# A change to a kernel

A Trainium2 kernel in raw Bass. Each change is traced through the code before it is run; then its result is given, and at the end why.

## The inputs

From the reference program:

~~~python
kernel_name = 'mk_flamingo_gated_d1_seqx_r4_9f9e9b'
~~~

The reference program's inputs, by name, type and shape:

~~~text
x: float32 [4, 1024, 256]
ctx_1024: float32 [4, 154, 256]
g_xattn: float32 [1]
g_ffn: float32 [1]
L0_xattn_Wq: float32 [256, 256]
L0_xattn_bq: float32 [256]
L0_xattn_Wk: float32 [256, 256]
L0_xattn_bk: float32 [256]
L0_xattn_Wv: float32 [256, 256]
L0_xattn_bv: float32 [256]
L0_xattn_Wo: float32 [256, 256]
L0_xattn_bo: float32 [256]
L0_ffn_W1: float32 [256, 1024]
L0_ffn_b1: float32 [1024]
L0_ffn_A1: float32 [3, 256, 8]
L0_ffn_B1: float32 [3, 8, 1024]
L0_ffn_R1: float32 [256, 3]
L0_ffn_W2: float32 [1024, 256]
L0_ffn_b2: float32 [256]
L0_ffn_A2: float32 [3, 1024, 8]
L0_ffn_B2: float32 [3, 8, 256]
L0_ffn_R2: float32 [1024, 3]
~~~

## The kernel

This version passes the check below. Parts that the changes do not touch are left out, as marked.

~~~python
from contextlib import ExitStack
import numpy as np
import concourse.bass as bass
from concourse import mybir
F32 = mybir.dt.float32
F32R = mybir.dt.float32r
ACT = mybir.ActivationFunctionType
ALU = mybir.AluOpType
AX = mybir.AxisListType
B, T, E, S, H = 4, 1024, 256, 154, 16
D = E // H
HID, NE, R = 1024, 3, 8
P = 128
CH = 512
UB = T // CH
TT = CH // P
FT = E // P
HT = HID // P
NG = H // 2
NQ = H // 4
SR = S - P
ZC = 28
NL = NE * R
W2N = E + ZC
HR = 64
KM = 6
LR = 96
EPS = 1e-5
DSEL = 16
class Count:
    def __init__(self, sem, per):
        self.sem, self.per = sem, per
    def at(self, n, k=None):
        return self.per * n + (self.per if k is None else k)
def build(nc, x, ctx_in, wq, wkv, wo, w1, w2, a1, lora, tables, turns, out):
    with ExitStack() as stack:
        def sb(name, shape, dt=F32):
            return stack.enter_context(nc.sbuf_tensor(name, shape, dt))
        def count(name, per):
            return Count(stack.enter_context(nc.semaphore(name)), per)
# ... lines 41 to 43 left out
        xT_hi = sb("xT_hi", [P, FT, CH], F32R)
        xT_lo = sb("xT_lo", [P, FT, CH], F32R)
# ... lines 46 to 50 left out
        qT = sb("qT", [P, NG, CH], F32R)
# ... lines 52 to 64 left out
        a1_sb = sb("a1_sb", [P, FT, 32])
# ... lines 66 to 68 left out
        km = sb("km", [P, NG, 2, S], F32R)
        kr = sb("kr", [P, 2, 5 * P], F32R)
# ... lines 71 to 85 left out
        half = sb("half", [P, TT])
# ... lines 87 to 100 left out
        def cols(n):
            nonlocal o
            o += n
            return tab[:, o - n:o]
        cos_k = cols(2 * D).rearrange("p (a r) -> p a r", a=2)
        sin_k = cols(2 * D).rearrange("p (a r) -> p a r", a=2)
        bk_b, bv_b, bo_b = cols(E), cols(E), cols(E)
        g_b, mask, bq_c = cols(2), cols(2), cols(2)
        psX = stack.enter_context(nc.psum_tensor("psX", [P, 4, CH], F32))
        psF = stack.enter_context(nc.psum_tensor("psF", [P, 3, CH], F32))
        psO = stack.enter_context(nc.psum_tensor("psO", [P, CH], F32))
        def pv_bank(g):
            return psF[:, g // 2, :] if g % 2 else psO[:, :]
        def hidden_bank(d, m):
            if d is LAST:
                return (psX[:, 0, :], psX[:, 1, :], psF[:, 0, :], psF[:, 1, :],
                        psF[:, 2, :], psX[:, 2, :], psX[:, 3, :], psX[:, 0, :])[m]
            return psF[:, (m + 1) % 3, :]
        def out_bank(d, k):
            if d is LAST:
                return (psX[:, 1, :], psF[:, 0, :], psF[:, 1, :], psF[:, 2, :])[k]
            if d is LAST - 1 and k == 3:
                return psX[:, 2, :]
            return psF[:, F_OF_K[k], :]
        x_loaded = count("x_loaded", 16)
# ... lines 126 to 145 left out
        x2T_ps, x2T_hi_s, x2T_lo_s = count("x2T_ps", FT), count("x2T_hi_s", FT), count("x2T_lo_s", FT)
# ... lines 147 to 150 left out
        max_ps, max_red = count("max_ps", TT * NG // 2), count("max_red", TT * NG // 2)
        maxT_ps = count("maxT_ps", 2)
        maxT_s, max_rows = ([count(f"{n}{f}", per) for f in range(2)] for n, per in (("maxT_s", 1), ("max_rows", 32)))
        sc_ps, sc_exp = count("sc_ps", 10), count("sc_exp", 10)
# ... lines 155 to 158 left out
        z1_ps, g1_v, g1_e = count("z1_ps", 1), count("g1_v", 9), count("g1_e", 1)
# ... lines 160 to 185 left out
        def low_args(n):
            hi, lo = halves[n]
            if n in ("lora1", "lora2"):
                return dict(out=lo, in0=staged[n][64:LR, :], in1=hi[64:LR, :].bitcast(F32), op=ALU.subtract)
            return dict(out=lo, in0=staged[n], in1=hi.bitcast(F32), op=ALU.subtract)
        def q_dst(t, s):
            return qT[2 * t + s::8, :, :].bitcast(F32)
        block = stack.enter_context(nc.Block())
        @block.sync
        def _(sp):
            sp.dma_start(x_ln[:, :, :], x_d[0, 0]).then_inc(x_loaded.sem, 16)
            def stage(n, src):
                sp.dma_start(staged[n], src).then_inc(w_loaded[n].sem, 16)
# ... lines 199 to 205 left out
            stage("wo", wo)
            sp.dma_start(a1_sb[:, :, :], a1.rearrange("p (f z) -> p f z", f=FT)).then_inc(a1_loaded.sem, 16)
            stage("lora1", lora[:, 0:HID])
            stage("lora2", lora[:, HID:HID + E])
            def rows_of_queries(c):
                for s in range(2):
                    sp.wait_ge(q_hi.sem, q_hi.at(c, s + 1))
                    sp.dma_start(q_dst(0, s), probs[:, 4 + s, :]).then_inc(q_rows.sem, 16)
                sp.dma_start(qT[KM::HR, :, :].bitcast(F32), zero[:, :].bitcast(F32)).then_inc(q_rows.sem, 16)
                for s in range(2):
                    sp.wait_ge(q_lo.sem, q_lo.at(c, s + 1))
                    sp.dma_start(q_dst(1, s), probs[:, s, :]).then_inc(q_rows.sem, 16)
            def rows_of_maxima(c):
                for f in range(2):
                    sp.wait_ge(maxT_s[f].sem, maxT_s[f].at(c))
                    for hh in range(2):
                        sp.dma_start(qT[HR * hh + KM:HR * hh + KM + 1, 4 * f:4 * f + 4, :].bitcast(F32),
                                     max_f[4 * hh:4 * hh + 4, f, :].bitcast(F32)).then_inc(max_rows[f].sem, 16)
            sp.wait_ge(q_zero.sem, 1)
            rows_of_queries(0)
# ... lines 226 to 235 left out
        def _(pool):
            nc.gpsimd.memset(ident_0, 0.0).then_inc(const_p.sem, 1)
            pool.wait_ge(const_p.sem, 1)
            nc.gpsimd.affine_select(out=ident_0, in_=ident_0, compare_op=ALU.not_equal, fill=1.0,
                                    base=0, pattern=[[-1, P]], channel_multiplier=1).then_inc(const_p.sem, 1)
            nc.gpsimd.memset(half[:, :], -0.5).then_inc(const_p.sem, 1)
            nc.gpsimd.memset(eps[:, :], EPS)
            nc.gpsimd.memset(zs[:, :, :].bitcast(F32), 0.0).then_inc(const_p.sem, 1)
# ... lines 244 to 246 left out
            def rstd(which, agg, eps_s, out_s, c):
                pool.wait_ge(agg.sem, agg.at(c))
                nc.gpsimd.tensor_tensor(ln_v[:, which, :], ln_m[:, which, :, 1], eps[:, :], ALU.add)
                nc.gpsimd.tensor_scalar(ln_n[:, which, :], ln_m[:, which, :, 0], -1.0, None,
                                        ALU.mult).then_inc(eps_s.sem, 1)
                pool.wait_ge(eps_s.sem, eps_s.at(c))
                nc.gpsimd.tensor_tensor(ln_r[:, which, :], ln_v[:, which, :], half[:, :],
                                        ALU.pow).then_inc(out_s.sem, 1)
                pool.wait_ge(out_s.sem, out_s.at(c, 1))
                nc.gpsimd.tensor_tensor(ln_b[:, which, :], ln_n[:, which, :], ln_r[:, which, :],
                                        ALU.mult).then_inc(out_s.sem, 1)
            def residual_base(b, u):
                pool.wait_ge(x1_loaded[u].sem, x1_loaded[u].at(b))
                for k in range(TT):
                    ins = nc.gpsimd.tensor_tensor(x1[:, u, k], x1[:, u, k], bo_b, ALU.add)
                ins.then_inc(xb_ready.sem, 1)
            def stage_low(n):
                pool.wait_ge(w_hi[n].sem, 1)
                nc.gpsimd.tensor_tensor(**low_args(n)).then_inc(w_lo[n].sem, 1)
            def step(b, u, first=False, last=False):
                c = 2 * b + u
                if not first:
# ... lines 269 to 280 left out
            nc.gpsimd.memset(zero[:, :].bitcast(F32), 0.0)
            nc.gpsimd.memset(qT[:, :, :].bitcast(F32), 0.0).then_inc(q_zero.sem, 1)
            stage_low("w1")
            pool.wait_ge(gbo_ready.sem, 1)
# ... lines 285 to 293 left out
        def _(act):
            def copy(out_ap, in_ap, **kw):
                return nc.scalar.activation(out_ap, in_ap, ACT.Copy, **kw)
            def stage_high(n):
                act.wait_ge(w_loaded[n].sem, 16)
                copy(halves[n][0], staged[n]).then_inc(w_hi[n].sem, 1)
            def heads_high(c, f2):
                act.wait_ge(o_back.sem, o_back.at(c, f2 + 1))
                copy(oT_hi[:, f2, :], o_t[:, f2, 1, :]).then_inc(o_hi.sem, 1)
            def store(b, u, e):
                act.wait_ge(y_out.sem, y_out.at(e))
                act.dma_start(out_d[b, u], x1[:, u]).then_inc(stored.sem, 16)
            def load(b, u, c):
                act.wait_ge(ln1_out.sem, ln1_out.at(c - 1))
                if u:
                    act.wait_ge(k_split.sem, k_split.at(b))
                act.dma_start(x_ln[:, :, :], x_d[b, u]).then_inc(x_loaded.sem, 16)
            def reload(b, u, c, full):
                if full:
                    act.wait_ge(stored.sem, stored.at(c - 2))
                else:
                    n = "wo" if u else "lora1"
                    act.wait_ge(w_lo[n].sem, 1)
                act.dma_start(x1[:, u], x_d[b, u]).then_inc(x1_loaded[u].sem, 16)
            def load_ctx(b, c):
                act.wait_ge(ln1_out.sem, ln1_out.at(c + 1))
                act.dma_start(ctx_sb[:, 0, :], ctx_in[b, 0:P]).then_inc(ctx_loaded.sem, 16)
                act.dma_start(ctx_sb[0:SR, 1, :], ctx_in[b, P:S]).then_inc(ctx_loaded.sem, 16)
            def xT_high(c):
                act.wait_ge(xT_ps.sem, xT_ps.at(c, 1))
                copy(xT_hi[:, 0, :], psF[:, 1, :]).then_inc(xT_hi_a.sem, 1)
            def x2T_high(d, bank=2):
                for f in range(FT):
                    act.wait_ge(x2T_ps.sem, x2T_ps.at(d, f + 1))
                    copy(xT_hi[:, f, :], psX[:, bank + f, :]).then_inc(x2T_hi_s.sem, 1)
            def ctx_copy(b):
                act.wait_ge(ctxT_ps.sem, ctxT_ps.at(b))
                copy(ctxT[:, :, :], psF[:, CTX_BANK[b > 0], 0:2 * S].rearrange("p (f s) -> p f s", f=FT)).then_inc(ctxT_s.sem, 1)
            def normalise(which, src, c, rstd, done, free, tiles=range(TT)):
                act.wait_ge(rstd.sem, rstd.at(c))
                if free is not None:
                    act.wait_ge(free[0].sem, free[0].at(free[1]))
                for k in tiles:
                    nc.scalar.activation(xn[:, k, :], src[:, k, :], ACT.Identity, bias=ln_b[:, which, k:k + 1],
                                         scale=ln_r[:, which, k:k + 1]).then_inc(done.sem, 1)
            def key_operands(b):
                act.wait_ge(km_ps.sem, km_ps.at(b, 2))
                for hh in range(2):
                    copy(km[:, 4:8, hh, 0:P], psX[:, 3, :].rearrange("p (g s) -> p g s", g=4),
                         scale=mask[:, hh:hh + 1]).then_inc(km_a.sem, 1)
                act.wait_ge(km_ps.sem, km_ps.at(b, 3))
                rest = psO[:, 0:NG * 32].rearrange("p (g s) -> p g s", g=NG)[:, :, 0:SR]
# ... lines 346 to 351 left out
            def q_high(c, first):
                if not first:
                    act.wait_ge(pv_ps.sem, pv_ps.at(c - 1))
                for s in range(2):
                    act.wait_ge(q_rot.sem, q_rot.at(c, s + 1))
                    copy(qh[:, s, :], q_c[:, s, :]).then_inc(q_hi.sem, 1)
                for s in range(2):
                    act.wait_ge(q_hi.sem, q_hi.at(c, s + 1))
                    if first and s == 0:
                        act.wait_ge(q_zero.sem, 1)
                    act.dma_start(q_dst(2, s), probs[:, 4 + s, :]).then_inc(q_rows.sem, 16)
            def relu(d, m):
                act.wait_ge(w1_ps.sem, w1_ps.at(d, m + 1))
                nc.scalar.activation(h_hi[:, m, :], hidden_bank(d, m), ACT.Relu).then_inc(w1_hi_s.sem, 1)
            def maxima_copy(c):
                act.wait_ge(maxT_ps.sem, maxT_ps.at(c, 1))
                copy(max_f[:, 0, :], psO[0:H // 2, :], scale=-1.0).then_inc(maxT_s[0].sem, 1)
            def gate2_exp(e, pr):
                act.wait_ge(g2_v.sem, g2_v.at(e, 8 * pr + 2))
                nc.scalar.activation(zex[:, 2 * pr:2 * pr + 2], zsh[:, 2 * pr:2 * pr + 2],
                                     ACT.Exp).then_inc(g2_e.sem, 1)
            def gate2_copy(e, pr):
                act.wait_ge(z2T_ps.sem, z2T_ps.at(e, pr + 1))
                copy(zT[:, 256 * pr:256 * pr + 256], psO[0:LR, 0:256]).then_inc(z2T_s.sem, 1)
            def gate1_exp(d):
                act.wait_ge(g1_v.sem, g1_v.at(d, 3))
                nc.scalar.activation(zex[:, :, :], zsh[:, :, :], ACT.Exp).then_inc(g1_e.sem, 1)
            def gate1_copy(d):
                act.wait_ge(z1T_ps.sem, z1T_ps.at(d))
                copy(zT[:, :], psO[0:LR, :]).then_inc(z1T_s.sem, 1)
            def step(b, u, first=False, second=False, last=False):
# ... lines 383 to 429 left out
                for i, (kind, n) in enumerate(SCORE_STEPS):
                    act.wait_ge(sc_ps.sem, sc_ps.at(c, i + 1))
                    if kind == "rest":
                        dst = probs_r[:, n:n + 2, :]
                    else:
                        dst = probs[:, n % 8:n % 8 + 2, :]
                        if n >= 8:
                            act.wait_ge(pv_ps.sem, pv_ps.at(c, n // 4 - 1))
                    nc.scalar.activation(dst, psX[:, 2 * (i % 2):2 * (i % 2) + 2, :], ACT.Exp).then_inc(sc_exp.sem, 1)
                    if i == 2 and not last:
                        xT_high(c + 1)
                    if i == 4 and not last and u == 1:
                        ctx_copy(b + 1)
                heads_high(c, 0)
                if last:
# ... lines 445 to 480 left out
        def _(dve):
            V = nc.vector
            def tile_stats(which, src, stat, tiles):
                for k in tiles:
                    V.bn_stats(ln_s[:, which, k, :], src[:, k, :]).then_inc(stat.sem, 1)
            def aggregate(which, c, stat, agg):
                dve.wait_ge(stat.sem, stat.at(c))
                V.memset(pace[:, :], 0.0)
                for k in range(TT):
                    V.bn_aggr(ln_m[:, which, k, :], ln_s[:, which, k, :]).then_inc(agg.sem, 1)
            def ln1_stats(c):
                dve.wait_ge(x_loaded.sem, x_loaded.at(c))
                tile_stats(0, x_ln, ln1_stat, range(TT))
                aggregate(0, c, ln1_stat, ln1_agg)
            def normalise2(d, u):
                dve.wait_ge(ln2_rstd.sem, ln2_rstd.at(d, 1))
                if d is not LAST:
                    dve.wait_ge(xT_ps.sem, xT_ps.at(d + 1))
                for k in (2, 3):
                    V.tensor_scalar(xn[:, k, :], x1[:, u, k, :], ln_m[:, 1, k, 0:1], ln_r[:, 1, k:k + 1],
                                    ALU.subtract, ALU.mult).then_inc(ln2_out_v.sem, 1)
            def gates_shift(v, n, i, K):
                nk = K.stop - K.start
                V.tensor_reduce(zmax[:, K], zc[:, K, NL:NL + NE], AX.X, ALU.max).then_inc(v.sem, 1)
                dve.wait_ge(v.sem, v.at(n, i + 1))
                V.tensor_tensor(zsh[:, K], zc[:, K, NL:NL + NE],
                                zmax[:, K].unsqueeze(2).to_broadcast([P, nk, NE]), ALU.subtract).then_inc(v.sem, 1)
# ... lines 508 to 528 left out
            def residual(d, u):
                for j in range(2):
                    dve.wait_ge(wo_ps.sem, wo_ps.at(d, j + 1))
                    if j == 0:
                        dve.wait_ge(xb_ready.sem, xb_ready.at(d))
                    V.scalar_tensor_tensor(out=x1[:, u, 2 * j:2 * j + 2, :],
                                           in0=psX[:, j, :].rearrange("p (k e) -> p k e", k=2),
                                           scalar=gate[:, 0:1], in1=x1[:, u, 2 * j:2 * j + 2, :],
                                           op0=ALU.mult, op1=ALU.add).then_inc(x1_s.sem, 1)
            def xT_split(c):
                dve.wait_ge(xT_ps.sem, xT_ps.at(c))
                V.tensor_copy(xT_hi[:, 1, :], psF[:, 2, :]).then_inc(xT_hi_v.sem, 1)
                for f, hi_s in enumerate((xT_hi_a, xT_hi_v)):
                    dve.wait_ge(hi_s.sem, hi_s.at(c))
                    V.tensor_tensor(xT_lo[:, f, :], psF[:, 1 + f, :], xT_hi[:, f, :].bitcast(F32),
                                    ALU.subtract).then_inc(xT_lo_s.sem, 1)
            def x2T_low(d, bank=2):
                for f in range(FT):
                    dve.wait_ge(x2T_hi_s.sem, x2T_hi_s.at(d, f + 1))
                    V.tensor_tensor(xT_lo[:, f, :], psX[:, bank + f, :], xT_hi[:, f, :].bitcast(F32),
                                    ALU.subtract).then_inc(x2T_lo_s.sem, 1)
            def q_products(c, u):
                dve.wait_ge(turn_loaded.sem, turn_loaded.at(u))
                for s in range(2):
                    dve.wait_ge(q_ps.sem, q_ps.at(c, s + 1))
                    for dst, w in ((q_c, s), (q_s, 1 - s)):
                        V.scalar_tensor_tensor(out=dst[:, w, :], in0=psX[:, s, :], scalar=bq_c[:, s:s + 1],
                                               in1=turn[:, u, w ^ s, :], op0=ALU.add, op1=ALU.mult).then_inc(q_prod.sem, 1)
            def q_turn(c):
                dve.wait_ge(q_prod.sem, q_prod.at(c))
                for s, op in enumerate((ALU.subtract, ALU.add)):
                    V.tensor_tensor(q_c[:, s, :], q_c[:, s, :], q_s[:, s, :], op).then_inc(q_rot.sem, 1)
            def q_low(c, parts=range(2)):
                for s in parts:
                    dve.wait_ge(q_hi.sem, q_hi.at(c, s + 1))
                    V.tensor_tensor(ql[:, s, :], q_c[:, s, :], qh[:, s, :].bitcast(F32), ALU.subtract).then_inc(q_lo.sem, 1)
            def values_bias(b):
                dve.wait_ge(v_ps.sem, v_ps.at(b))
                V.tensor_tensor(v_sb[:, :, 0:D], psF[:, 2, 0:E].rearrange("p (h d) -> p h d", d=D),
                                bv_b.rearrange("p (h d) -> p h d", d=D), ALU.add).then_inc(v_evac.sem, 1)
                for j in range(4):
                    q = slice(32 * j, 32 * j + SR)
                    V.tensor_tensor(vr_sb[q, :, 32 * j:32 * j + D],
                                    psF[q, 2, E:2 * E].rearrange("p (g j d) -> p g j d", j=4, d=D)[:, :, j, :],
                                    bv_b[q, :].rearrange("p (g j d) -> p g j d", j=4, d=D)[:, :, j, :],
                                    ALU.add).then_inc(v_evac.sem, 1)
            def keys_bias(b):
                dve.wait_ge(k_ps.sem, k_ps.at(b))
                V.tensor_tensor(k_ev[:, 0, :], psF[:, 2, 0:E], bk_b, ALU.add).then_inc(k_evac.sem, 1)
                V.tensor_tensor(k_ev[0:SR, 1, :], psF[0:SR, 2, E:2 * E], bk_b[0:SR, :], ALU.add).then_inc(k_evac.sem, 1)
# ... lines 579 to 596 left out
            def key_operands(b):
                dve.wait_ge(km_ps.sem, km_ps.at(b, 1))
                for hh in range(2):
                    V.tensor_scalar(km[:, 0:4, hh, 0:P], psX[:, 2, :].rearrange("p (g s) -> p g s", g=4),
                                    mask[:, hh:hh + 1], None, ALU.mult).then_inc(km_v.sem, 1)
                dve.wait_ge(km_a.sem, km_a.at(b))
                rest = psO[:, 0:NG * 32].rearrange("p (g s) -> p g s", g=NG)[:, :, 0:SR]
                for hh in range(2):
                    V.tensor_scalar(km[:, :, hh, P:S], rest, mask[:, hh:hh + 1], None, ALU.mult).then_inc(km_v.sem, 1)
            def h_low(d, m):
                dve.wait_ge(w1_hi_s.sem, w1_hi_s.at(d, m + 1))
                V.scalar_tensor_tensor(out=h_lo[:, m, :], in0=hidden_bank(d, m), scalar=0.0,
                                       in1=h_hi[:, m, :].bitcast(F32), op0=ALU.max,
                                       op1=ALU.subtract).then_inc(w1_lo_s.sem, 1)
            def reduce_max(c, i):
                half, k, j = i // 8, i % 8 // 2, i % 2
                dve.wait_ge(max_ps.sem, max_ps.at(c, i + 1))
                V.tensor_reduce(max_t[:, k, half, :].rearrange("p (h g) -> p g h", h=2)[:, 2 * j:2 * j + 2, :],
                                psX[:, 2 * j:2 * j + 2, 0:2 * S].rearrange("p g (h s) -> p g h s", h=2),
                                AX.X, ALU.max).then_inc(max_red.sem, 1)
            def copy_z2(d, k):
                n = (2, 3, 1, 4)[k] if d is LAST - 1 else (1, 2, 4, 3)[k] if d is LAST else k + 1
                dve.wait_ge(w2_ps.sem, w2_ps.at(d, n))
                z = psX[:, 2, 0:ZC] if d is LAST and k == 3 else out_bank(d, k)[:, E:W2N]
                V.tensor_copy(zc[:, k, 0:ZC], z).then_inc(g2_c.sem, 1)
            def gates2(d, pr):
                dve.wait_ge(g2_c.sem, g2_c.at(d, 3 if d is LAST - 1 and pr == 0 else 2 * pr + 2))
                K = slice(2 * pr, 2 * pr + 2)
                gates_shift(g2_v, d, 8 * pr, K)
                gates_weigh(g2_v, g2_e, d, 8 * pr, K, g2_e.at(d, pr + 1))
            def finish(d, u, k):
                dve.wait_ge(y_ps.sem, y_ps.at(d, k + 1))
                V.scalar_tensor_tensor(out=x1[:, u, k, :], in0=out_bank(d, k)[:, 0:E], scalar=gate[:, 1:2],
                                       in1=x1[:, u, k, :], op0=ALU.mult, op1=ALU.add).then_inc(y_out.sem, 1)
            def head_blocks(c, g):
                dve.wait_ge(pv_ps.sem, pv_ps.at(c, 2 if g < 2 else 4))
                V.transpose(heads_t[:, g, :, :].rearrange("p c r -> p (c r)"), pv_bank(g)).then_inc(pv_t.sem, 1)
            def head_norm(c, f2):
                G2 = slice(2 * f2, 2 * f2 + 2)
                hv = heads_t[:, G2, :, :]
                packed = heads_t[:, 2 * f2, :, :].rearrange("p c (g d) -> p g c d", g=2)
                dve.wait_ge(pv_t.sem, pv_t.at(c, 2 * f2 + 2))
                V.reciprocal(den[:, G2, :], hv[:, :, :, DSEL]).then_inc(den_inv.sem, 1)
                dve.wait_ge(den_inv.sem, den_inv.at(c, f2 + 1))
                V.tensor_tensor(packed, hv[:, :, :, 0:D], den[:, G2, :].unsqueeze(3).to_broadcast([P, 2, 16, D]),
                                ALU.mult).then_inc(o_norm.sem, 1)
            def head_back(c, f2):
                dve.wait_ge(o_norm.sem, o_norm.at(c, f2 + 1))
                V.transpose(o_t[:, f2, 1, :], o_t[:, f2, 0, :]).then_inc(o_back.sem, 1)
            def head_low(c, f2):
                dve.wait_ge(o_hi.sem, o_hi.at(c, f2 + 1))
                V.tensor_tensor(oT_lo[:, f2, :], o_t[:, f2, 1, :], oT_hi[:, f2, :].bitcast(F32),
                                ALU.subtract).then_inc(o_lo.sem, 1)
            def gates1_shift(d):
                dve.wait_ge(z1_ps.sem, z1_ps.at(d))
                z = psX[:, 3, 0:P]
                V.transpose(zc[:, :, :].rearrange("p k z -> p (k z)"), z).then_inc(g1_v.sem, 1)
                dve.wait_ge(g1_v.sem, g1_v.at(d, 1))
                gates_shift(g1_v, d, 1, slice(0, TT))
            def gates1_weigh(d):
                gates_weigh(g1_v, g1_e, d, 1, slice(0, TT), g1_e.at(d))
            def ln2_stats(d, u):
                dve.wait_ge(x1_s.sem, x1_s.at(d))
                tile_stats(1, x1[:, u], ln2_stat, range(TT))
                aggregate(1, d, ln2_stat, ln2_agg)
            def step(b, u, first=False, second=False, last=False):
# ... lines 663 to 718 left out
                if first:
                    for i in range(16):
                        reduce_max(c, i)
                        if i == 5:
                            ln1_stats(c + 1)
                else:
                    gates1_shift(d)
                    if full:
                        finish(e, u, 2)
                    gates1_weigh(d)
                    reduce_max(c, 0)
                    if full:
                        finish(e, u, 3)
                    reduce_max(c, 1)
                    for m in range(HT):
                        if m < HT - 1:
                            reduce_max(c, 2 * m + 2)
                        h_low(d, m)
                        if m < HT - 1:
                            reduce_max(c, 2 * m + 3)
                dve.wait_ge(maxT_ps.sem, maxT_ps.at(c))
                V.tensor_scalar(max_f[:, 1, :], psO[0:H // 2, :], -1.0, None, ALU.mult).then_inc(maxT_s[1].sem, 1)
                if not last:
                    xT_split(c + 1)
                if first:
                    dve.wait_ge(w_lo["w2a"].sem, 1)
# ... lines 745 to 757 left out
            V.memset(ks[:, :, :, :].bitcast(F32), 0.0).then_inc(const_v.sem, 1)
            V.memset(kr[:, :, :].bitcast(F32), 0.0).then_inc(const_v.sem, 1)
            V.memset(v_sb[:, :, :], 0.0).then_inc(const_v.sem, 1)
            V.memset(vr_sb[:, :, :], 0.0).then_inc(const_v.sem, 1)
# ... lines 762 to 814 left out
        def _(pe):
            mm = nc.tensor.matmul
            ident = ident_r[:, :].bitcast(F32)
            def tokens(k):
                return slice(P * k, P * k + P)
            def transpose_x(c, banks, src_s, ps):
                pe.wait_ge(src_s.sem, src_s.at(c))
                for f in range(FT):
                    for k in range(TT):
                        ins = nc.tensor.transpose(banks[:, f, tokens(k)], xn[:, k, P * f:P * f + P], ident)
                    ins.then_inc(ps.sem, 1)
            def transpose_x2(d, bank=2):
                for n, k in enumerate((0, 2, 1, 3)):
                    done = ln2_out_v if k >= 2 else ln2_out_a
                    pe.wait_ge(done.sem, done.at(d, k % 2 + 1))
                    for f in range(FT):
                        ins = nc.tensor.transpose(psX[:, bank + f, tokens(k)], xn[:, k, P * f:P * f + P], ident)
                        if n == TT - 1:
                            ins.then_inc(x2T_ps.sem, 1)
            def ctx_transposed(b, src):
                pe.wait_ge(ctx_loaded.sem, ctx_loaded.at(b))
                if src is ctx_sb:
                    pe.wait_ge(xT_lo_s.sem, xT_lo_s.at(2 * b))
                bank = CTX_BANK[b > 0]
                for f in range(FT):
                    nc.tensor.transpose(psF[:, bank, S * f:S * f + P], src[:, 0, P * f:P * f + P], ident)
                    ins = nc.tensor.transpose(psF[:, bank, S * f + P:S * f + S], src[0:SR, 1, P * f:P * f + P],
                                              ident[0:SR, 0:SR])
                ins.then_inc(ctxT_ps.sem, 1)
            def project_q(c, first):
# ... lines 845 to 847 left out
                if first:
                    pe.wait_ge(w_lo["wq"].sem, 1)
                for s in range(2):
                    n = 0
                    for a, w in ((xT_hi, wq_hi), (xT_lo, wq_hi), (xT_hi, wq_lo)):
                        for f in range(FT):
                            ins = mm(psX[:, s, :], w[:, f, P * s:P * s + P], a[:, f, :], start=n == 0, stop=n == 5)
                            n += 1
                    ins.then_inc(q_ps.sem, 1)
            def project_out(d, c, second):
                if c is not None:
                    pe.wait_ge(q_prod.sem, q_prod.at(c))
                if second:
                    pe.wait_ge(w_lo["wo"].sem, 1)
                pe.wait_ge(o_hi.sem, o_hi.at(d))
                pe.wait_ge(o_lo.sem, o_lo.at(d))
                for k in range(TT):
                    o_ps = psX[:, k // 2, E * (k % 2):E * (k % 2) + E]
                    n = 0
                    for a, w in ((oT_hi, wo_hi), (oT_lo, wo_hi), (oT_hi, wo_lo)):
                        for f in range(2):
                            ins = mm(o_ps, a[:, f, tokens(k)], w[:, f, :], start=n == 0, stop=n == 5)
                            n += 1
                    if k % 2:
                        ins.then_inc(wo_ps.sem, 1)
            def project_k(b):
                pe.wait_ge(ctxT_s.sem, ctxT_s.at(b))
                for o, n, rows in ((0, P, slice(0, P)), (E, SR, slice(P, S))):
                    for f in range(FT):
                        ins = mm(psF[0:n, 2, o:o + E], ctxT[:, f, rows], wkv_sb[:, f, 0:E], start=f == 0, stop=f == FT - 1)
                ins.then_inc(k_ps.sem, 1)
            def project_v(b):
                pe.wait_ge(k_evac.sem, k_evac.at(b))
                for f in range(FT):
                    mm(psF[:, 2, 0:E], ctxT[:, f, 0:P], wkv_sb[:, f, E:2 * E], start=f == 0, stop=f == FT - 1)
                for f in range(FT):
                    for j in range(4):
                        ins = mm(psF[32 * j:32 * j + SR, 2, E:2 * E], ctxT[:, f, P:S], wkv_sb[:, f, E:2 * E],
                                 start=f == 0, stop=f == FT - 1)
                ins.then_inc(v_ps.sem, 1)
            def router1(d, second=False):
                pe.wait_ge(x2T_hi_s.sem, x2T_hi_s.at(d))
                pe.wait_ge(x2T_lo_s.sem, x2T_lo_s.at(d))
                if second:
                    pe.wait_ge(a1_loaded.sem, 16)
                    for n in ("w1", "w2a", "w2b", "lora1", "lora2"):
                        pe.wait_ge(w_lo[n].sem, 1)
                    pe.wait_ge(pv_t.sem, pv_t.at(d))
                n = 0
                for a in (xT_hi, xT_lo):
                    for f in range(FT):
                        for k in range(TT):
                            z = psX[32 * k:32 * k + 32, 3, 0:P]
                            ins = mm(z, a1_sb[:, f, :], a[:, f, tokens(k)].bitcast(F32), start=n == 0, stop=n == 3)
                        n += 1
                ins.then_inc(z1_ps.sem, 1)
            def lora1_operand(d):
                pe.wait_ge(g1_v.sem, g1_v.at(d))
                o_ps = psO[0:LR, :].rearrange("r (j k p) -> r k j p", j=4, k=TT)
                for k in range(TT):
                    ins = nc.tensor.transpose(o_ps[:, k].bitcast(F32R), zs[:, k, :], ident_r[:, :])
                ins.then_inc(z1T_ps.sem, 1)
            def hidden_main(d, m, second=False, parts=(0, 1)):
                if d is LAST:
                    if 2 <= m < 6:
                        pe.wait_ge(y_out.sem, y_out.at(d - 1, m - 1))
                    elif m == 6:
                        pe.wait_ge(g1_v.sem, g1_v.at(d, 1))
                    elif m == 7:
                        pe.wait_ge(w1_lo_s.sem, w1_lo_s.at(d, 1))
                elif parts[0] == 0:
                    if m >= 3:
                        pe.wait_ge(w1_lo_s.sem, w1_lo_s.at(d, m - 2))
                    elif not second:
                        pe.wait_ge(y_out.sem, y_out.at(d - 1, m + 2))
                ops = [(a, w, f) for a, w in ((xT_hi, w1_hi), (xT_lo, w1_hi), (xT_hi, w1_lo)) for f in range(FT)]
                for n in range(3 * parts[0], 3 * parts[-1] + 3):
                    a, w, f = ops[n]
                    mm(hidden_bank(d, m), w[:, f, P * m:P * m + P], a[:, f, :], start=n == 0, stop=False)
            def hidden_lora(d, m):
                if m == 0:
                    pe.wait_ge(z1T_s.sem, z1T_s.at(d))
                mm(hidden_bank(d, m), lora_sb[:, P * m:P * m + P], zT[:, :], start=False, stop=True).then_inc(w1_ps.sem, 1)
            def key_transposes(b):
                pe.wait_ge(k_split.sem, k_split.at(b))
                for g in range(NG):
                    ins = nc.tensor.transpose(psX[:, 2 + g // 4, tokens(g % 4)].bitcast(F32R), ks[:, 0, g, :], ident_r[:, :])
                    if g % 4 == 3:
                        ins.then_inc(km_ps.sem, 1)
                for g in range(NG):
                    ins = nc.tensor.transpose(psO[:, 32 * g:32 * g + SR].bitcast(F32R), ks[0:SR, 1, g, :],
                                              ident_r[0:SR, 0:SR])
                ins.then_inc(km_ps.sem, 1)
            def max_scores(c, i):
                half, k, j = i // 8, i % 8 // 2, i % 2
                if i == 0:
                    pe.wait_ge(q_rows.sem, q_rows.at(c))
                if i == 1 and c:
                    pe.wait_ge(g1_v.sem, g1_v.at(c - 1, 1))
                if i >= 2:
                    pe.wait_ge(max_red.sem, max_red.at(c, i - 1))
                for g in range(4 * half + 2 * j, 4 * half + 2 * j + 2):
                    ins = mm(psX[:, g % 4, 0:2 * S].rearrange("p (h s) -> p h s", h=2), qT[:, g, tokens(k)],
                             km[:, g, :, 0:S], start=True, stop=True)
                ins.then_inc(max_ps.sem, 1)
            def out_tile(d, k, m0=0, m1=HT):
                if k == 0 and d is not LAST:
                    pe.wait_ge(w1_hi_s.sem, w1_hi_s.at(d))
                    pe.wait_ge(w1_lo_s.sem, w1_lo_s.at(d))
                if k == 3 and m0 == 0 and d is not LAST and d is not LAST - 1:
                    pe.wait_ge(y_out.sem, y_out.at(d, 1))
                cs = slice(0, E if k == 3 and d is LAST else W2N)
                for m in range(m0, m1):
                    if k == 0 and d is LAST:
                        pe.wait_ge(w1_hi_s.sem, w1_hi_s.at(d, m + 1))
                        pe.wait_ge(w1_lo_s.sem, w1_lo_s.at(d, max(m + 1, 2)))
                    for i, (a, w) in enumerate(((h_hi, w2_hi), (h_lo, w2_hi), (h_hi, w2_lo))):
                        ins = mm(out_bank(d, k)[:, cs], a[:, m, tokens(k)], w[:, m, cs],
                                 start=m == 0 and i == 0, stop=m == HT - 1 and i == 2)
                if m1 == HT and not (k == 3 and d is LAST):
                    ins.then_inc(w2_ps.sem, 1)
            def last_routes():
                for m in range(HT):
                    for i, (a, w) in enumerate(((h_hi, w2_hi), (h_lo, w2_hi), (h_hi, w2_lo))):
                        ins = mm(psX[:, 2, 0:ZC], a[:, m, tokens(3)], w[:, m, E:W2N],
                                 start=m == 0 and i == 0, stop=m == HT - 1 and i == 2)
                ins.then_inc(w2_ps.sem, 1)
            def lora2_operand(d, pr):
                pe.wait_ge(g2_v.sem, g2_v.at(d, 8 * pr + 8))
                if pr == 1:
                    pe.wait_ge(z2T_s.sem, z2T_s.at(d, 1))
                for j in range(2):
                    ins = nc.tensor.transpose(psO[0:LR, tokens(j)].bitcast(F32R), zs[:, 2 * pr + j, :], ident_r[:, :])
                ins.then_inc(z2T_ps.sem, 1)
            def out_lora(d, pr):
                pe.wait_ge(z2T_s.sem, z2T_s.at(d, pr + 1))
                for k in (2 * pr, 2 * pr + 1):
                    mm(out_bank(d, k)[:, 0:E], zT[:, tokens(k)], lora_sb[:, HID:HID + E], start=False, stop=True,
                       skip_group_check=True).then_inc(y_ps.sem, 1)
            def max_transposed(c, half, first):
                pe.wait_ge(max_red.sem, max_red.at(c, 8 * half + 8))
                if half:
                    pe.wait_ge(maxT_s[0].sem, maxT_s[0].at(c))
                elif not first:
                    pe.wait_ge(z1T_s.sem, z1T_s.at(c - 1))
                for k in range(TT):
                    ins = nc.tensor.transpose(psO[0:H // 2, tokens(k)].bitcast(F32R), max_t[:, k, half, :], ident_r[:, :])
                ins.then_inc(maxT_ps.sem, 1)
            def scores(c, i):
                if i < 2:
                    pe.wait_ge(max_red.sem, max_red.at(c, 15 + i))
                else:
                    pe.wait_ge(sc_exp.sem, sc_exp.at(c, i - 1))
                if i % 5 == 0:
                    pe.wait_ge(max_rows[i // 5].sem, max_rows[i // 5].at(c))
                kind, n = SCORE_STEPS[i]
                if kind == "rest":
                    for k in range(4):
                        for hh in range(2):
                            rows = slice(HR * hh, HR * hh + HR)
                            ins = mm(psX[:, 2 * (i % 2) + hh, :], kr[rows, n // 2, P * k:P * k + P], qT[rows, 2 * n + k, :],
                                     start=k == 0, stop=k == 3)
                else:
                    for hh in range(2):
                        rows = slice(HR * hh, HR * hh + HR)
                        ins = mm(psX[:, 2 * (i % 2) + hh, :], km[rows, n // 2, hh, 0:P], qT[rows, n // 2, :],
                                 start=True, stop=True)
                ins.then_inc(sc_ps.sem, 1)
            def values_rest(c, g, first, last):
                pe.wait_ge(sc_exp.sem, sc_exp.at(c, (1, 1, 6, 6)[g]))
                if g == 0:
                    pe.wait_ge(maxT_s[1].sem, maxT_s[1].at(c))
                    if first:
                        pe.wait_ge(const_v.sem, 6)
                if g == 2:
                    pe.wait_ge(pv_t.sem, pv_t.at(c, 1))
                if g == 3 and not last:
                    pe.wait_ge(xT_lo_s.sem, xT_lo_s.at(c + 1, 1))
                mm(pv_bank(g), vr_sb[:, g, :], probs_r[:, g, :], start=True, stop=False)
            def values(c, part):
                pe.wait_ge(sc_exp.sem, sc_exp.at(c, (3, 5, 8, 10)[part]))
                for p in (2 * part, 2 * part + 1):
                    for hh in range(2):
                        g, j = 2 * (p // 4) + hh, (p + 2 * hh) % 4
                        ins = mm(pv_bank(g)[32 * j:32 * j + 32, :], v_sb[:, 4 * g + j, :], probs[:, 2 * (p % 4) + hh, :],
                                 start=False, stop=True)
                ins.then_inc(pv_ps.sem, 1)
            def step(b, u, first=False, second=False, last=False):
# ... lines 1036 to 1067 left out
                if first:
                    for i in range(16):
                        max_scores(c, i)
                        if i == 9:
                            max_transposed(c, 0, first)
                else:
                    transpose_x2(d)
                    if full:
                        out_tile(e, 3, HT - 2, HT)
                    pe.wait_ge(x1_s.sem, x1_s.at(d))
                    max_scores(c, 0)
                    router1(d, second)
                    hidden_main(d, 0, second, (0,))
                    if full:
                        lora2_operand(e, 1)
                    max_scores(c, 1)
                    if full:
                        out_lora(e, 1)
                    hidden_main(d, 0, second, (1,))
                    hidden_main(d, 1, second)
                    lora1_operand(d)
                    for m in range(2, HT):
                        max_scores(c, 2 * m - 2)
                        hidden_main(d, m, second, (0,))
                        if m == 2:
                            hidden_lora(d, 0)
                        max_scores(c, 2 * m - 1)
                        if m == 5:
                            max_transposed(c, 0, False)
                        hidden_main(d, m, second, (1,))
                        hidden_lora(d, m - 1)
                    max_scores(c, 14)
                    hidden_lora(d, 7)
                    max_scores(c, 15)
                scores(c, 0)
                max_transposed(c, 1, first)
                scores(c, 1)
                if last:
                    pe.wait_ge(w1_hi_s.sem, w1_hi_s.at(d))
                    pe.wait_ge(w1_lo_s.sem, w1_lo_s.at(d))
                    out_tile(LAST - 1, 2, 0, 3)
                else:
                    if not first:
                        pe.wait_ge(w1_lo_s.sem, w1_lo_s.at(d))
# ... lines 1112 to 1135 left out
                if not last:
                    pe.wait_ge(sc_exp.sem, sc_exp.at(c, 9))
                    project_q(c + 1, False)
                values(c, 3)
# ... lines 1140 to 1183 left out
SCORE_STEPS = [("rest", 0), ("main", 0), ("main", 2), ("main", 4), ("main", 6),
               ("rest", 2), ("main", 8), ("main", 10), ("main", 12), ("main", 14)]
CTX_BANK = (0, 2)
LAST = B * UB - 1
QT_ACT = [0, 1, 2, 3, 4, 6]
F_OF_K = [0, 1, 2, 0]
# ... lines 1190 to 1193 left out
    def cs(pos, down):
        pos = pos.astype(f)
        scale = (base[None, :] ** (pos[:, None] / f(E))).astype(f)
        if down:
            scale = (f(1.0) / scale).astype(f)
        ang = pos[:, None] * inv[None, :]
        c, s = np.cos(ang).astype(f) * scale, np.sin(ang).astype(f) * scale
        return np.concatenate([c, c], 1), np.concatenate([-s, s], 1)
# ... lines 1202 to 1211 left out
def kernel(**inputs):
# ... lines 1213 to 1224 left out
    def lora_router(a, r):
        n = a.shape[1]
        return _np.concatenate([a.transpose(1, 0, 2).reshape(n, NL), r, _np.zeros((n, 1), r.dtype)], 1)
# ... lines 1228 to 1240 left out
    rows = _np.concatenate([i["L0_xattn_bk"], i["L0_xattn_bv"][perm_v], i["L0_xattn_bo"],
                            i["g_xattn"], i["g_ffn"]])
# ... lines 1243 to 1247 left out
    args = [nc.dram_tensor(n, a.shape, mybir.dt.from_np(a.dtype), kind="ExternalInput").ap()
            for n, a in arrays.items()]
    args.append(nc.dram_tensor("out_0_dram", (B, T, E), F32, kind="ExternalOutput").ap())
# ... lines 1251 to 1254 left out
~~~

## The check

Each version is built for the chip and then run in the instruction-level simulator with its race detector on. The run must end, and the outputs must be finite and agree with the reference within bounds. A version can fail by a data race, a semaphore race, a deadlock, NaN or inf, wrong values, a read of memory that it has not written, or a refusal by the build. The simulator fills memory that was never written with NaN and refuses most reads of bytes that still belong to an earlier tile.

## Change 1, to the kernel above

~~~diff
--- before.py
+++ after.py
@@ -111,6 +111,10 @@
         psO = stack.enter_context(nc.psum_tensor("psO", [P, CH], F32))
         def pv_bank(g):
             return psF[:, g // 2, :] if g % 2 else psO[:, :]
+        def router_bank(d):
+            return psX[:, 3 if d is LAST else 1, :]
+        def q_bank(c, s):
+            return psX[:, s + 2 if c else s, :]
         def hidden_bank(d, m):
             if d is LAST:
                 return (psX[:, 0, :], psX[:, 1, :], psF[:, 0, :], psF[:, 1, :],
@@ -435,7 +439,7 @@
                         dst = probs[:, n % 8:n % 8 + 2, :]
                         if n >= 8:
                             act.wait_ge(pv_ps.sem, pv_ps.at(c, n // 4 - 1))
-                    nc.scalar.activation(dst, psX[:, 2 * (i % 2):2 * (i % 2) + 2, :], ACT.Exp).then_inc(sc_exp.sem, 1)
+                    nc.scalar.activation(dst, psX[:, 2 * (1 - i % 2):2 * (1 - i % 2) + 2, :], ACT.Exp).then_inc(sc_exp.sem, 1)
                     if i == 2 and not last:
                         xT_high(c + 1)
                     if i == 4 and not last and u == 1:
@@ -552,7 +556,7 @@
                 for s in range(2):
                     dve.wait_ge(q_ps.sem, q_ps.at(c, s + 1))
                     for dst, w in ((q_c, s), (q_s, 1 - s)):
-                        V.scalar_tensor_tensor(out=dst[:, w, :], in0=psX[:, s, :], scalar=bq_c[:, s:s + 1],
+                        V.scalar_tensor_tensor(out=dst[:, w, :], in0=q_bank(c, s), scalar=bq_c[:, s:s + 1],
                                                in1=turn[:, u, w ^ s, :], op0=ALU.add, op1=ALU.mult).then_inc(q_prod.sem, 1)
             def q_turn(c):
                 dve.wait_ge(q_prod.sem, q_prod.at(c))
@@ -609,7 +613,7 @@
                                        in1=h_hi[:, m, :].bitcast(F32), op0=ALU.max,
                                        op1=ALU.subtract).then_inc(w1_lo_s.sem, 1)
             def reduce_max(c, i):
-                half, k, j = i // 8, i % 8 // 2, i % 2
+                half, k, j = i // 8, i % 8 // 2, 1 - i % 2
                 dve.wait_ge(max_ps.sem, max_ps.at(c, i + 1))
                 V.tensor_reduce(max_t[:, k, half, :].rearrange("p (h g) -> p g h", h=2)[:, 2 * j:2 * j + 2, :],
                                 psX[:, 2 * j:2 * j + 2, 0:2 * S].rearrange("p g (h s) -> p g h s", h=2),
@@ -649,7 +653,7 @@
                                 ALU.subtract).then_inc(o_lo.sem, 1)
             def gates1_shift(d):
                 dve.wait_ge(z1_ps.sem, z1_ps.at(d))
-                z = psX[:, 3, 0:P]
+                z = router_bank(d)[:, 0:P]
                 V.transpose(zc[:, :, :].rearrange("p k z -> p (k z)"), z).then_inc(g1_v.sem, 1)
                 dve.wait_ge(g1_v.sem, g1_v.at(d, 1))
                 gates_shift(g1_v, d, 1, slice(0, TT))
@@ -723,19 +727,20 @@
                             ln1_stats(c + 1)
                 else:
                     gates1_shift(d)
+                    reduce_max(c, 0)
                     if full:
                         finish(e, u, 2)
                     gates1_weigh(d)
-                    reduce_max(c, 0)
                     if full:
                         finish(e, u, 3)
                     reduce_max(c, 1)
+                    reduce_max(c, 2)
                     for m in range(HT):
                         if m < HT - 1:
-                            reduce_max(c, 2 * m + 2)
+                            reduce_max(c, 2 * m + 3)
                         h_low(d, m)
-                        if m < HT - 1:
-                            reduce_max(c, 2 * m + 3)
+                        if m < HT - 2:
+                            reduce_max(c, 2 * m + 4)
                 dve.wait_ge(maxT_ps.sem, maxT_ps.at(c))
                 V.tensor_scalar(max_f[:, 1, :], psO[0:H // 2, :], -1.0, None, ALU.mult).then_inc(maxT_s[1].sem, 1)
                 if not last:
@@ -851,7 +856,7 @@
                     n = 0
                     for a, w in ((xT_hi, wq_hi), (xT_lo, wq_hi), (xT_hi, wq_lo)):
                         for f in range(FT):
-                            ins = mm(psX[:, s, :], w[:, f, P * s:P * s + P], a[:, f, :], start=n == 0, stop=n == 5)
+                            ins = mm(q_bank(c, s), w[:, f, P * s:P * s + P], a[:, f, :], start=n == 0, stop=n == 5)
                             n += 1
                     ins.then_inc(q_ps.sem, 1)
             def project_out(d, c, second):
@@ -885,29 +890,31 @@
                         ins = mm(psF[32 * j:32 * j + SR, 2, E:2 * E], ctxT[:, f, P:S], wkv_sb[:, f, E:2 * E],
                                  start=f == 0, stop=f == FT - 1)
                 ins.then_inc(v_ps.sem, 1)
+            def router_part(d, a, done, first_term):
+                for f in range(FT):
+                    pe.wait_ge(done.sem, done.at(d, f + 1))
+                    for k in range(TT):
+                        z = router_bank(d)[32 * k:32 * k + 32, 0:P]
+                        ins = mm(z, a1_sb[:, f, :], a[:, f, tokens(k)].bitcast(F32),
+                                 start=first_term and f == 0, stop=not first_term and f == 1)
+                return ins
             def router1(d, second=False):
-                pe.wait_ge(x2T_hi_s.sem, x2T_hi_s.at(d))
-                pe.wait_ge(x2T_lo_s.sem, x2T_lo_s.at(d))
                 if second:
                     pe.wait_ge(a1_loaded.sem, 16)
                     for n in ("w1", "w2a", "w2b", "lora1", "lora2"):
                         pe.wait_ge(w_lo[n].sem, 1)
                     pe.wait_ge(pv_t.sem, pv_t.at(d))
-                n = 0
-                for a in (xT_hi, xT_lo):
-                    for f in range(FT):
-                        for k in range(TT):
-                            z = psX[32 * k:32 * k + 32, 3, 0:P]
-                            ins = mm(z, a1_sb[:, f, :], a[:, f, tokens(k)].bitcast(F32), start=n == 0, stop=n == 3)
-                        n += 1
-                ins.then_inc(z1_ps.sem, 1)
+                router_part(d, xT_hi, x2T_hi_s, True)
+                if d is not LAST:
+                    hidden_main(d, 0, second, 0, 2)
+                router_part(d, xT_lo, x2T_lo_s, False).then_inc(z1_ps.sem, 1)
             def lora1_operand(d):
                 pe.wait_ge(g1_v.sem, g1_v.at(d))
                 o_ps = psO[0:LR, :].rearrange("r (j k p) -> r k j p", j=4, k=TT)
                 for k in range(TT):
                     ins = nc.tensor.transpose(o_ps[:, k].bitcast(F32R), zs[:, k, :], ident_r[:, :])
                 ins.then_inc(z1T_ps.sem, 1)
-            def hidden_main(d, m, second=False, parts=(0, 1)):
+            def hidden_main(d, m, second=False, first=0, end=6):
                 if d is LAST:
                     if 2 <= m < 6:
                         pe.wait_ge(y_out.sem, y_out.at(d - 1, m - 1))
@@ -915,13 +922,13 @@
                         pe.wait_ge(g1_v.sem, g1_v.at(d, 1))
                     elif m == 7:
                         pe.wait_ge(w1_lo_s.sem, w1_lo_s.at(d, 1))
-                elif parts[0] == 0:
+                elif first == 0:
                     if m >= 3:
                         pe.wait_ge(w1_lo_s.sem, w1_lo_s.at(d, m - 2))
                     elif not second:
                         pe.wait_ge(y_out.sem, y_out.at(d - 1, m + 2))
                 ops = [(a, w, f) for a, w in ((xT_hi, w1_hi), (xT_lo, w1_hi), (xT_hi, w1_lo)) for f in range(FT)]
-                for n in range(3 * parts[0], 3 * parts[-1] + 3):
+                for n in range(first, end):
                     a, w, f = ops[n]
                     mm(hidden_bank(d, m), w[:, f, P * m:P * m + P], a[:, f, :], start=n == 0, stop=False)
             def hidden_lora(d, m):
@@ -939,7 +946,7 @@
                                               ident_r[0:SR, 0:SR])
                 ins.then_inc(km_ps.sem, 1)
             def max_scores(c, i):
-                half, k, j = i // 8, i % 8 // 2, i % 2
+                half, k, j = i // 8, i % 8 // 2, 1 - i % 2
                 if i == 0:
                     pe.wait_ge(q_rows.sem, q_rows.at(c))
                 if i == 1 and c:
@@ -1005,12 +1012,12 @@
                     for k in range(4):
                         for hh in range(2):
                             rows = slice(HR * hh, HR * hh + HR)
-                            ins = mm(psX[:, 2 * (i % 2) + hh, :], kr[rows, n // 2, P * k:P * k + P], qT[rows, 2 * n + k, :],
+                            ins = mm(psX[:, 2 * (1 - i % 2) + hh, :], kr[rows, n // 2, P * k:P * k + P], qT[rows, 2 * n + k, :],
                                      start=k == 0, stop=k == 3)
                 else:
                     for hh in range(2):
                         rows = slice(HR * hh, HR * hh + HR)
-                        ins = mm(psX[:, 2 * (i % 2) + hh, :], km[rows, n // 2, hh, 0:P], qT[rows, n // 2, :],
+                        ins = mm(psX[:, 2 * (1 - i % 2) + hh, :], km[rows, n // 2, hh, 0:P], qT[rows, n // 2, :],
                                  start=True, stop=True)
                 ins.then_inc(sc_ps.sem, 1)
             def values_rest(c, g, first, last):
@@ -1075,30 +1082,29 @@
                     if full:
                         out_tile(e, 3, HT - 2, HT)
                     pe.wait_ge(x1_s.sem, x1_s.at(d))
+                    router1(d, second)
                     max_scores(c, 0)
-                    router1(d, second)
-                    hidden_main(d, 0, second, (0,))
+                    hidden_main(d, 0, second, 2)
                     if full:
                         lora2_operand(e, 1)
                     max_scores(c, 1)
                     if full:
                         out_lora(e, 1)
-                    hidden_main(d, 0, second, (1,))
+                    max_scores(c, 2)
                     hidden_main(d, 1, second)
                     lora1_operand(d)
                     for m in range(2, HT):
-                        max_scores(c, 2 * m - 2)
-                        hidden_main(d, m, second, (0,))
+                        max_scores(c, 2 * m - 1)
+                        hidden_main(d, m, second, 0, 3)
                         if m == 2:
                             hidden_lora(d, 0)
-                        max_scores(c, 2 * m - 1)
+                        max_scores(c, 2 * m)
                         if m == 5:
                             max_transposed(c, 0, False)
-                        hidden_main(d, m, second, (1,))
+                        hidden_main(d, m, second, 3)
                         hidden_lora(d, m - 1)
-                    max_scores(c, 14)
+                    max_scores(c, 15)
                     hidden_lora(d, 7)
-                    max_scores(c, 15)
                 scores(c, 0)
                 max_transposed(c, 1, first)
                 scores(c, 1)
~~~

### Trace

1. Hunks in order.
 - New `router_bank` (psX 1, or 3 for LAST) and `q_bank` (psX 0,1 for c=0, else 2,3).
 - ACT exp of score step i reads psX pair `1 - i % 2`.
 - `q_products` reads `q_bank`.
 - `reduce_max` takes `j = 1 - i % 2`.
 - `gates1_shift` reads `router_bank`.
 - DVE step reorders the reduces 0..15.
 - `project_q` writes `q_bank`.
 - `router1` is split into hi and lo parts, with hidden ops 0,1 of m=0 between them; `hidden_main` takes `first, end`.
 - `max_scores` takes the new j.
 - `scores` writes the new pair.
 - PE step reorders router1, max scores and hidden parts.

2. Score banks. PE writes `psX[:, 2 * (1 - i % 2) + hh, :]` and ACT reads `psX[:, 2 * (1 - i % 2):...+ 2, :]`. i=0 uses banks 2,3; i=1 uses 0,1; i=8 uses 2,3; i=9 uses 0,1. Score i>=2 waits `sc_exp.at(c, i - 1)`, meaning exp i-2, which read the same pair. Score 0 waits `max_red.at(c, 15)`, reduce 14, with j=1, banks 2,3. Score 1 waits 16, reduce 15, banks 0,1. Both pairs are free when written.

3. Max scores. i=0 gives j=1: g=2,3, banks 2,3. i=8 gives half 1, j=1: g=6,7, banks 2,3. The reduce reads `psX[:, 2 * j:2 * j + 2]` and writes `max_t` slots 2j..2j+1, so each g keeps its slot. The wait `max_red.at(c, i - 1)` covers reduce i-2 on the same pair. Every (half, k, j) is still visited once, so `max_transposed` at 8 reduces still finds half 0 whole.

4. Does project_q collide with the last exps? It waits `sc_exp.at(c, 9)`, exp 8, the last reader of banks 2,3. `q_bank(c + 1, s)` is 2,3, while exp 9 still reads 0,1. Different banks, so no collision. `project_out` then writes banks 0,1; `values(c, 3)` waited for exp 9 earlier on PE, and `o_hi` lies behind it too.

5. Readers of q in banks 2,3. `transpose_x2` writes `psX[:, bank + f]` with bank 2. Has `q_products` finished? `project_out` waits `q_prod.at(c)` when c is given, and its output feeds the residual, `ln2_out_*` and so the transposes. PE order starts the transposes after it, so the DVE read is over.

6. `key_transposes` also writes banks 2,3 through `psX[:, 2 + g // 4, ...]`. For c=0, q remains in 0,1 and the two do not meet. For a later batch the danger is key transposes issued before q_products has read. Their place in step is left out. If they come after `project_out`, its `q_prod` wait covers them. The printed lines cannot close this; it stays as residual risk.

7. First step. `max_scores(0, 0)` now writes banks 2,3, which key_operands read. The matmul reads all of km up to S, whose tail comes from DVE's `rest` writes, and those follow `dve.wait_ge(km_a.sem, km_a.at(b))`. Whatever wait makes that tail ready covers bank 2 and bank 3 reads as well. Some key_operands lines and PE waits are left out. `max_scores(0, 1)` in banks 0,1 stands behind `q_rows`, which follows q_hi, q_rot and q_prod.

8. Router in bank 1. The residual reads psX 0,1 and increments x1_s; `pe.wait_ge(x1_s.sem, x1_s.at(d))` now stands right before `router1`. The writes are `router_bank(d)[32 * k:32 * k + 32, 0:P]`. Next writer of bank 1 is max score 1, waiting `g1_v.at(c - 1, 1)`, the transpose that read the router. Max score 0 is in 2,3 and needs x2T readers finished: the lo part waits `x2T_lo_s.at(d, 1)` and `(d, 2)`, the last reads of each bank. Closed.

9. Accumulation. The hi part has start at f=0 for each of four k; each k owns one 32-partition quadrant. The Trainium skill, "PSUM — Partial Sum Buffer", says clearing is per bank and quadrant, so the four starts are independent. Hidden ops between are in psF bank 1, another bank. Stop falls on lo, f=1. Terms are unchanged, and `return ins` gives z1_ps one increment per d.

10. Hidden m=0. `hidden_main(d, 0, second, 0, 2)` runs ops 0,1 on xT_hi, both waited for. It waits `y_out.at(d - 1, 2)`, finishes 0 and 1, freeing psF 1. Could this wait, now ahead of z1_ps, lock? DVE's next finishes after `gates1_shift` are k=2 and 3, so 0 and 1 lie before it in DVE order, and their out_lora was already ahead of router1 on PE. No cycle. The second call has first=2, ops 2..5; total 0..5. With `second`, its weight and pv_t waits stand before the hi part.

11. LAST. The router writes bank 3, now after only `x2T_hi_s` waits. Is bank 3 still read by `x2T_low`? With bank=2 that would race. The call is left out. Evidence: `out_bank(LAST - 1, 3)` occupies psX 2 until y_out 4, for which `hidden_main(LAST, 5)` waits; hidden 0 and 1 go to psX 0,1 with no wait of their own, leaning on router1's waits. That fits bank=0, leaving bank 3 free after exp 8. Not fully proved, but strongly indicated. The tail skips the inner hidden call through `if d is not LAST`.

12. Sequence of reduces. DVE: 0, finish 2, weigh, finish 3, 1, 2; m=0: 3, h0, 4; m=1: 5, h1, 6; m=5: 13, h5, 14; m=6: 15, h6; m=7: h7. PE: 0, 1, 2; m=2: 3, 4; m=5: 9, 10; m=7: 13, 14; then 15. Both run 0..15 in order.

13. Deadlock, first trips. DVE reduce 0 needs PE max 0, issued right after z1_ps; q_rows had to be complete before router1 in the former order, so no later DVE op feeds it. Finish 2 needs `out_lora(e, 1)`, after max 1, which needs only g1_v 1. Max 2 needs reduce 0. `hidden_main(d, 1)` needs y_out 3; lora1_operand needs the weigh, which follows finish 2. Max 3 needs reduce 1, behind finish 3, fed by the same out_lora.

14. Middle and end. m=3: max 5 needs reduce 3; hidden 3 needs h0, whose lora went out at m=2; max 6 needs reduce 4, after h0. m=5: max 10 needs reduce 8, after h2, whose lora went out at m=3. m=7: max 14 needs reduce 12, after h4, whose lora went out at m=5. Max 15 needs reduce 13, before h5. h7 needs `hidden_lora(d, 7)`, after max 15. All advance.

15. Operands: same shapes, one bank per matmul, and both router banks lie in psX. No new semaphore increment exists, and counts per step are the same. At most one VectorE tensor input comes from PSUM.

16. Forecast: a pass. The riskiest new access is q in banks 2,3, closed against exp 8 by `sc_exp.at(c, 9)` and against x2 transposes by `q_prod.at(c)`. What remains open is the unseen place of key_transposes and the LAST transpose bank; either would show as a data race.

Verdict before the run: it passes the check (chance of passing: 82 in 100).

### Result

The version passed the check. It also gave the right result on a Trainium2 chip.

## Why change 1 passed

A near version failed with a data race:

~~~text
PsumBankConflict: PSUM bank conflict (core 0): PE WRITE(psX) and the earlier DVE READ(psX) both use PSUM bank 0, partitions 0-31, and nothing orders them: the earlier instruction is DVE instruction #75 and engine PE is only synchronized with DVE instructions through #74.
Prior Instruction I-1270 : DVE TensorReduce wait:S[max_ps]>=16 out=[dt.float32r@max_t_set+56:[[64, 128], [1, 2], [4, 2]]] in=[dt.float32@psX_set:[[2048, 128], [512, 2], [154, 2], [1, 154]]] op=AluOpType.max axis=AxisListType.X  update:S[max_red]++1
[cut]
~~~

From that version to this one:

~~~diff
--- before.py
+++ after.py
@@ -114,4 +114,6 @@
         def router_bank(d):
             return psX[:, 3 if d is LAST else 1, :]
+        def q_bank(c, s):
+            return psX[:, s + 2 if c else s, :]
         def hidden_bank(d, m):
             if d is LAST:
@@ -438,5 +440,5 @@
                         if n >= 8:
                             act.wait_ge(pv_ps.sem, pv_ps.at(c, n // 4 - 1))
-                    nc.scalar.activation(dst, psX[:, 2 * (i % 2):2 * (i % 2) + 2, :], ACT.Exp).then_inc(sc_exp.sem, 1)
+                    nc.scalar.activation(dst, psX[:, 2 * (1 - i % 2):2 * (1 - i % 2) + 2, :], ACT.Exp).then_inc(sc_exp.sem, 1)
                     if i == 2 and not last:
                         xT_high(c + 1)
@@ -555,5 +557,5 @@
                     dve.wait_ge(q_ps.sem, q_ps.at(c, s + 1))
                     for dst, w in ((q_c, s), (q_s, 1 - s)):
-                        V.scalar_tensor_tensor(out=dst[:, w, :], in0=psX[:, s, :], scalar=bq_c[:, s:s + 1],
+                        V.scalar_tensor_tensor(out=dst[:, w, :], in0=q_bank(c, s), scalar=bq_c[:, s:s + 1],
                                                in1=turn[:, u, w ^ s, :], op0=ALU.add, op1=ALU.mult).then_inc(q_prod.sem, 1)
             def q_turn(c):
@@ -855,5 +857,5 @@
                     for a, w in ((xT_hi, wq_hi), (xT_lo, wq_hi), (xT_hi, wq_lo)):
                         for f in range(FT):
-                            ins = mm(psX[:, s, :], w[:, f, P * s:P * s + P], a[:, f, :], start=n == 0, stop=n == 5)
+                            ins = mm(q_bank(c, s), w[:, f, P * s:P * s + P], a[:, f, :], start=n == 0, stop=n == 5)
                             n += 1
                     ins.then_inc(q_ps.sem, 1)
@@ -1011,10 +1013,10 @@
                         for hh in range(2):
                             rows = slice(HR * hh, HR * hh + HR)
-                            ins = mm(psX[:, 2 * (i % 2) + hh, :], kr[rows, n // 2, P * k:P * k + P], qT[rows, 2 * n + k, :],
+                            ins = mm(psX[:, 2 * (1 - i % 2) + hh, :], kr[rows, n // 2, P * k:P * k + P], qT[rows, 2 * n + k, :],
                                      start=k == 0, stop=k == 3)
                 else:
                     for hh in range(2):
                         rows = slice(HR * hh, HR * hh + HR)
-                        ins = mm(psX[:, 2 * (i % 2) + hh, :], km[rows, n // 2, hh, 0:P], qT[rows, n // 2, :],
+                        ins = mm(psX[:, 2 * (1 - i % 2) + hh, :], km[rows, n // 2, hh, 0:P], qT[rows, n // 2, :],
                                  start=True, stop=True)
                 ins.then_inc(sc_ps.sem, 1)
~~~

The easiest place to break was the hand-over from the maxima to the scores. The change sets `j = 1 - i % 2`, so reduce 14 reads psX banks 2,3 and reduce 15 reads banks 0,1. `scores(c, 0)` waits `max_red.at(c, 15)`, which proves only reduces 0 to 14.

The near version still wrote score 0 to `psX[:, 2 * (i % 2) + hh, :]`, banks 0,1. The message names that case: the reduce with `wait:S[max_ps]>=16` is i=15 of c=0, it reads bank 0, and PE is synchronized with DVE only through #74, one instruction earlier.

Here `2 * (1 - i % 2)` sends score 0 to banks 2,3, and score 1 to banks 0,1 behind `max_red.at(c, 16)`. ACT reads the same flipped pairs. In the original kernel reduce 14 had j=0, so the same wait guarded banks 0,1.

The flip moves the last score to banks 0,1. `project_q` waits only `sc_exp.at(c, 9)`, so `q_bank` puts the next q in banks 2,3, whose last exp is i=8.

The deciding rule, that two engines' accesses to one PSUM bank and quadrant need an order, comes from the message and the PSUM skill page.

The trace in hindsight. The forecast was right. Step 2 decided it: it paired score 0 with reduce 14 in banks 2,3 and score 1 with reduce 15 in banks 0,1, exactly the pairing the near version lacked. Step 4 rightly closed q against the last exp. 

Step 16 ranks q in banks 2,3 as riskiest, while the near version's run failed at the score hand-over, already closed in step 2.

Steps 5, 6, 7, 10 and 11 rest partly on left-out lines: the order of `project_out`, `key_transposes`, the start-up waits, the earlier `out_lora`, and the LAST transpose bank. The simulator pass settles that those places raise no fault there; the chip run shows a right result.

To carry over. When a change swaps which PSUM pair each alternating step uses, recount the waits at both ends of the sequence: which reader the first following write has waited for, and which reader may still be in flight when the next user writes.
